# DLRM tower: more second-half tables looked up by one-hot matmul, one line's copy-out moved to VectorE, and the interaction matmul trimmed to its live rows

A Trainium2 kernel in raw Bass, reviewed for correctness before it was run.

## The reference

~~~python
import numpy as np
import jax
import jax.numpy as jnp
def _softmax(x, axis=-1):
    return jax.nn.softmax(x, axis=axis)
def _gelu(x):
    return jax.nn.gelu(x, approximate=True)
def _silu(x):
    return jax.nn.silu(x)
def _sigmoid(x):
    return jax.nn.sigmoid(x)
def _layernorm(x, axis=-1, eps=1e-05):
    m = jnp.mean(x, axis=axis, keepdims=True)
    v = jnp.var(x, axis=axis, keepdims=True)
    return (x - m) / jnp.sqrt(v + eps)
def _scatter_add(tgt, idx, src, axis=0):
    return tgt.at[idx].add(src)
def _segment_sum(src, seg, n):
    return jax.ops.segment_sum(src, seg, n)
kernel_name = 'mk_dlrm_tower_d1_rec_r8_fac55b'
def setup_inputs(seed: int=0):
    np.random.seed(seed)
    _w = jnp.asarray
    def _rec_inputs():
        import jax
        import jax.numpy as jnp
        _tk = jax.random.key(seed)
        ids = jnp.stack([jax.random.randint(jax.random.fold_in(_tk, 200 + f), (512,), 0, v, jnp.int32) for f, v in enumerate([12500, 1250, 125000, 1250, 12500, 12500, 1000, 1250, 1250, 1250, 12500, 1250, 1000, 1000, 1250, 12500, 1250, 1000, 12500, 1250, 1000, 1250, 1000, 1250, 1000, 12500])], axis=1)
        tbl_0 = 0.05 * jax.random.normal(jax.random.fold_in(_tk, 500 + 0), (12500, 128), jnp.float32)
        tbl_1 = 0.05 * jax.random.normal(jax.random.fold_in(_tk, 500 + 1), (1250, 128), jnp.float32)
        tbl_2 = 0.05 * jax.random.normal(jax.random.fold_in(_tk, 500 + 2), (125000, 128), jnp.float32)
        tbl_3 = 0.05 * jax.random.normal(jax.random.fold_in(_tk, 500 + 3), (1250, 128), jnp.float32)
        tbl_4 = 0.05 * jax.random.normal(jax.random.fold_in(_tk, 500 + 4), (12500, 128), jnp.float32)
        tbl_5 = 0.05 * jax.random.normal(jax.random.fold_in(_tk, 500 + 5), (12500, 128), jnp.float32)
        tbl_6 = 0.05 * jax.random.normal(jax.random.fold_in(_tk, 500 + 6), (1000, 128), jnp.float32)
        tbl_7 = 0.05 * jax.random.normal(jax.random.fold_in(_tk, 500 + 7), (1250, 128), jnp.float32)
        tbl_8 = 0.05 * jax.random.normal(jax.random.fold_in(_tk, 500 + 8), (1250, 128), jnp.float32)
        tbl_9 = 0.05 * jax.random.normal(jax.random.fold_in(_tk, 500 + 9), (1250, 128), jnp.float32)
        tbl_10 = 0.05 * jax.random.normal(jax.random.fold_in(_tk, 500 + 10), (12500, 128), jnp.float32)
        tbl_11 = 0.05 * jax.random.normal(jax.random.fold_in(_tk, 500 + 11), (1250, 128), jnp.float32)
        tbl_12 = 0.05 * jax.random.normal(jax.random.fold_in(_tk, 500 + 12), (1000, 128), jnp.float32)
        tbl_13 = 0.05 * jax.random.normal(jax.random.fold_in(_tk, 500 + 13), (1000, 128), jnp.float32)
        tbl_14 = 0.05 * jax.random.normal(jax.random.fold_in(_tk, 500 + 14), (1250, 128), jnp.float32)
        tbl_15 = 0.05 * jax.random.normal(jax.random.fold_in(_tk, 500 + 15), (12500, 128), jnp.float32)
        tbl_16 = 0.05 * jax.random.normal(jax.random.fold_in(_tk, 500 + 16), (1250, 128), jnp.float32)
        tbl_17 = 0.05 * jax.random.normal(jax.random.fold_in(_tk, 500 + 17), (1000, 128), jnp.float32)
        tbl_18 = 0.05 * jax.random.normal(jax.random.fold_in(_tk, 500 + 18), (12500, 128), jnp.float32)
        tbl_19 = 0.05 * jax.random.normal(jax.random.fold_in(_tk, 500 + 19), (1250, 128), jnp.float32)
        tbl_20 = 0.05 * jax.random.normal(jax.random.fold_in(_tk, 500 + 20), (1000, 128), jnp.float32)
        tbl_21 = 0.05 * jax.random.normal(jax.random.fold_in(_tk, 500 + 21), (1250, 128), jnp.float32)
        tbl_22 = 0.05 * jax.random.normal(jax.random.fold_in(_tk, 500 + 22), (1000, 128), jnp.float32)
        tbl_23 = 0.05 * jax.random.normal(jax.random.fold_in(_tk, 500 + 23), (1250, 128), jnp.float32)
        tbl_24 = 0.05 * jax.random.normal(jax.random.fold_in(_tk, 500 + 24), (1000, 128), jnp.float32)
        tbl_25 = 0.05 * jax.random.normal(jax.random.fold_in(_tk, 500 + 25), (12500, 128), jnp.float32)
        _rk = jax.random.fold_in(_tk, 7)
        r_dense_features = -0.000520686 + 1.00062 * jax.random.normal(jax.random.fold_in(_rk, 101), (512, 128), jnp.float32)
        W_top1 = 0.0405887 * jax.random.normal(jax.random.fold_in(_tk, 801), (607, 512), jnp.float32)
        W_top2 = 0.0441942 * jax.random.normal(jax.random.fold_in(_tk, 802), (512, 256), jnp.float32)
        W_top3 = 0.0625 * jax.random.normal(jax.random.fold_in(_tk, 803), (256, 1), jnp.float32)
        b_top1 = jnp.zeros((512,), jnp.float32)
        b_top2 = jnp.zeros((256,), jnp.float32)
        return (r_dense_features, ids, tbl_0, tbl_1, tbl_2, tbl_3, tbl_4, tbl_5, tbl_6, tbl_7, tbl_8, tbl_9, tbl_10, tbl_11, tbl_12, tbl_13, tbl_14, tbl_15, tbl_16, tbl_17, tbl_18, tbl_19, tbl_20, tbl_21, tbl_22, tbl_23, tbl_24, tbl_25, W_top1, b_top1, W_top2, b_top2, W_top3)
    r_dense_features, ids, tbl_0, tbl_1, tbl_2, tbl_3, tbl_4, tbl_5, tbl_6, tbl_7, tbl_8, tbl_9, tbl_10, tbl_11, tbl_12, tbl_13, tbl_14, tbl_15, tbl_16, tbl_17, tbl_18, tbl_19, tbl_20, tbl_21, tbl_22, tbl_23, tbl_24, tbl_25, W_top1, b_top1, W_top2, b_top2, W_top3 = _rec_inputs()
    def _L0_rec_setup():
        import jax, jax.numpy as jnp
        import numpy as np
        F = 26
        N = F + 1
        _TRIU_I, _TRIU_J = np.triu_indices(N, k=1)
        key = jax.random.key(seed)
        k1, k2 = jax.random.split(key)
        B, D = (2048, 128)
        dense_features = jax.random.normal(k1, (B, D), dtype=jnp.float32)
        sparse_features = jax.random.normal(k2, (B, F, D), dtype=jnp.float32)
        return {'dense_features': dense_features, 'sparse_features': sparse_features}
    _L0_rec_all = _L0_rec_setup()
    _L0_rec_in = {k: v for k, v in _L0_rec_all.items() if k in ()}
    del _L0_rec_all
    return {'r_dense_features': r_dense_features, 'ids': ids, 'tbl_0': tbl_0, 'tbl_1': tbl_1, 'tbl_2': tbl_2, 'tbl_3': tbl_3, 'tbl_4': tbl_4, 'tbl_5': tbl_5, 'tbl_6': tbl_6, 'tbl_7': tbl_7, 'tbl_8': tbl_8, 'tbl_9': tbl_9, 'tbl_10': tbl_10, 'tbl_11': tbl_11, 'tbl_12': tbl_12, 'tbl_13': tbl_13, 'tbl_14': tbl_14, 'tbl_15': tbl_15, 'tbl_16': tbl_16, 'tbl_17': tbl_17, 'tbl_18': tbl_18, 'tbl_19': tbl_19, 'tbl_20': tbl_20, 'tbl_21': tbl_21, 'tbl_22': tbl_22, 'tbl_23': tbl_23, 'tbl_24': tbl_24, 'tbl_25': tbl_25, 'W_top1': W_top1, 'b_top1': b_top1, 'W_top2': W_top2, 'b_top2': b_top2, 'W_top3': W_top3}
def reference(r_dense_features, ids, tbl_0, tbl_1, tbl_2, tbl_3, tbl_4, tbl_5, tbl_6, tbl_7, tbl_8, tbl_9, tbl_10, tbl_11, tbl_12, tbl_13, tbl_14, tbl_15, tbl_16, tbl_17, tbl_18, tbl_19, tbl_20, tbl_21, tbl_22, tbl_23, tbl_24, tbl_25, W_top1, b_top1, W_top2, b_top2, W_top3):
    import jax
    import jax.numpy as jnp
    def _L0_rec_ref(dense_features, sparse_features):
        import jax, jax.numpy as jnp
        import numpy as np
        F = 26
        N = F + 1
        _TRIU_I, _TRIU_J = np.triu_indices(N, k=1)
        combined = jnp.concatenate([dense_features[:, None, :], sparse_features], axis=1)
        interactions = jnp.einsum('bnd,bmd->bnm', combined, combined)
        interactions_flat = interactions[:, _TRIU_I, _TRIU_J]
        return jnp.concatenate([dense_features, interactions_flat], axis=1)
    e = jnp.stack([tbl_0[ids[:, 0]], tbl_1[ids[:, 1]], tbl_2[ids[:, 2]], tbl_3[ids[:, 3]], tbl_4[ids[:, 4]], tbl_5[ids[:, 5]], tbl_6[ids[:, 6]], tbl_7[ids[:, 7]], tbl_8[ids[:, 8]], tbl_9[ids[:, 9]], tbl_10[ids[:, 10]], tbl_11[ids[:, 11]], tbl_12[ids[:, 12]], tbl_13[ids[:, 13]], tbl_14[ids[:, 14]], tbl_15[ids[:, 15]], tbl_16[ids[:, 16]], tbl_17[ids[:, 17]], tbl_18[ids[:, 18]], tbl_19[ids[:, 19]], tbl_20[ids[:, 20]], tbl_21[ids[:, 21]], tbl_22[ids[:, 22]], tbl_23[ids[:, 23]], tbl_24[ids[:, 24]], tbl_25[ids[:, 25]]], axis=1)
    z = _L0_rec_ref(r_dense_features, e)
    z = z.reshape(z.shape[0], -1)
    h = jnp.concatenate([z, r_dense_features], axis=1)
    h = jnp.maximum(h @ W_top1 + b_top1, 0.0)
    h = jnp.maximum(h @ W_top2 + b_top2, 0.0)
    y = h @ W_top3
    return y
_drawn_inputs = setup_inputs
def setup_inputs(seed=0):
    import zlib
    import numpy as np
    out = dict(_drawn_inputs(seed))
    spreads = {'b_top1': (0.0, 0.1), 'b_top2': (0.0, 0.1)}
    factors = {}
    for name, (base, spread) in spreads.items():
        noise = np.random.default_rng([zlib.crc32(name.encode()), seed]).standard_normal(out[name].shape)
        drawn = base * np.exp(spread * noise) if base else spread * noise
        out[name] = jnp.asarray(drawn.astype(out[name].dtype))
    for name, factor in factors.items():
        out[name] = (out[name] * factor).astype(out[name].dtype)
    return out
~~~

## The kernel before

This version passed the check below.

~~~python
from contextlib import ExitStack
import concourse.bass as bass
from concourse import mybir
P = 128
ALU = mybir.AluOpType
ACT = mybir.ActivationFunctionType
F32 = mybir.dt.float32
F32R = mybir.dt.float32r
I32 = mybir.dt.int32
Q = 4
QP = P // Q
LINE = 4
SAMPLES = 4
SLOT = P
PARTS = 4
CHUNKS = 8
DVE_CHUNKS = (3, 6)
PICKED = (5, 6)
SPREAD = 4
RAW = 2
def dlrm_tower(nc, dense, ids, ids_by_table, tables, W1, b1, W2, b2, W3, out):
    B, D = dense.shape
    F = len(tables)
    N = F + 1
    H1 = W1.shape[1]
    H2 = W2.shape[1]
    TILES = B // P
    M1, M2 = H1 // P, H2 // P
    GROUPS = P // SAMPLES // PARTS
    HB = P // PARTS
    fit = [f for f in range(F) if tables[f].shape[0] <= CHUNKS * P and tables[f].shape[0] % CHUNKS == 0]
    A0, A = PICKED
    picked = fit[-A0:] + fit[-A:-A0]
    K = tables[picked[0]].shape[0] // CHUNKS
    assert all(tables[f].shape[0] == K * CHUNKS for f in picked)
    gathered_tables = [[f for f in range(F) if f not in picked[:n]] for n in PICKED]
    lines = []
    for t in range(TILES):
        features = [1 + f for f in gathered_tables[t * 2 // TILES]]
        first = LINE - 1 if t == 0 else LINE
        lines += [(t, features[:first])]
        lines += [(t, features[i:i + LINE]) for i in range(first, len(features), LINE)]
    assert TILES == LINE
    def line_of(t, i):
        return next(k for k in range(len(lines)) if lines[k][0] == t and 1 + gathered_tables[t * 2 // TILES][i] in lines[k][1])
    def lines_of(tiles):
        return sum(t < tiles for t, _ in lines)
    COPIES = 2
    AT = COPIES
    COLS = N - 1
    T4 = (COLS - COPIES) // Q
    assert D == P and N + COPIES <= QP and T4 * Q == COLS - COPIES
    assert W1.shape[0] == 2 * D + N * (N - 1) // 2
    def first_pair_row(j):
        return D + j * N - j * (j + 1) // 2
    def runs(features):
        found, i = [], 0
        while i < len(features):
            step = features[i + 1] - features[i] if i + 1 < len(features) else 1
            n = 1
            while i + n < len(features) and features[i + n] == features[i] + n * step:
                n += 1
            if n == 2 and step > 1 and i + 2 < len(features):
                n, step = 1, 1
            found.append((i, features[i], step, n))
            i += n
        return found
    HALF = B // 2
    picks = [(0, a) for a in range(A0)] + [(1, a) for a in range(A)]
    splits = {i: a for i, (h, a) in enumerate(picks) if h == 0 or a >= A0}
    TURN_AT = (0, 1, 3, 4)
    EARLY = 7
    def first_phase():
        line = 0
        for i in range(EARLY):
            yield "pick", i
            if i == 0:
                yield "turn_dense", 0
            if i in TURN_AT:
                yield "turn", line
                line += 1
        while line < lines_of(1):
            yield "turn", line
            line += 1
    def later_phases():
        line, pick = lines_of(1), EARLY
        for t in range(TILES):
            parts = [("interact", PARTS * t + i) for i in range(PARTS)]
            before = [("layer3", t - 1)] if t else []
            after = [("layer3", t)] if t == TILES - 1 else []
            first = ["pick"] if t == 0 else []
            work = [parts[0], *before, *first, parts[1], "pick", "turn", parts[2], "pick", "turn", parts[3],
                    "turn", ("layer1_low", t), "turn", ("layer1_high", t), "turn", "turn", ("layer2", t), *after]
            for w in work:
                if w == "pick":
                    if pick < len(picks) and (t > 0 or pick not in splits):
                        yield "pick", pick
                        pick += 1
                elif w == "turn":
                    if line < min(lines_of(t + 2), len(lines)):
                        yield "turn", line
                        line += 1
                else:
                    yield w
            assert line == min(lines_of(t + 2), len(lines))
    order = [*first_phase(), *later_phases()]
    def before(what, work):
        return sum(w == what for w, _ in order[:order.index(work)])
    pick_copied_by = ["act" if i % 2 else "dve" for i in range(len(picks))]
    with ExitStack() as ctx:
        def sb(name, shape, dt=F32):
            return ctx.enter_context(nc.sbuf_tensor(name, shape, dt))
        def psum(name, shape):
            return ctx.enter_context(nc.psum_tensor(name, shape, F32))
        def sem(name):
            return ctx.enter_context(nc.semaphore(name))
        ids_sb = sb("ids_sb", [P, TILES, F], I32)
        ids_spread = sb("ids_spread", [P, SPREAD, HALF], I32)
        dense_sb = sb("dense_sb", [P, TILES, D])
        rows = sb("rows", [P, 2, F - A0, D])
        raw = sb("raw", [K, RAW, CHUNKS, D])
        high = sb("high", [K, A, CHUNKS, D], F32R)
        low = sb("low", [K, A, CHUNKS, D], F32R)
        onehot = sb("onehot", [K, 2, CHUNKS, HALF], F32R)
        row_of = sb("row_of", [K, CHUNKS])
        minus_row_of = sb("minus_row_of", [K, CHUNKS])
        turned = sb("turned", [P, TILES, P, QP])
        pairs = sb("pairs", [P, T4, P])
        ident = sb("ident", [P, P])
        zero = sb("zero", [P, 1])
        w_pairs = sb("w_pairs", [P, T4, H1])
        w_dense = sb("w_dense", [P, 2, H1])
        w2 = sb("w2", [P, M1, H2])
        w3 = sb("w3", [P, M2])
        bias1 = sb("bias1", [P, M1])
        bias2 = sb("bias2", [P, M2])
        h1 = sb("h1", [P, M1, P])
        h2 = sb("h2", [P, M2, P])
        y = sb("y", [1, B])
        ps_turn = [psum(f"ps_turn{i}", [P, LINE, P]) for i in range(2)]
        ps_pairs = [psum(f"ps_pairs{i}", [P, GROUPS, SLOT]) for i in range(2)]
        ps_mlp = [psum(f"ps_mlp{i}", [P, LINE, P]) for i in range(2)]
        ps_h1 = [ps_mlp[0][:, 0, :], ps_mlp[0][:, 1, :], ps_mlp[1][:, 0, :], ps_pairs[0][:, 0, :]]
        ps_picked = [ps[:, 0:HALF // P, :] for ps in ps_mlp]
        ids0_loaded = sem("ids0_loaded")
        ids_loaded = sem("ids_loaded")
        dense_loaded = sem("dense_loaded")
        ident_zeroed = sem("ident_zeroed")
        constants_ready = sem("constants_ready")
        zero_ready = sem("zero_ready")
        gathered = [sem(f"gathered_{k}") for k in range(len(lines))]
        raw_loaded = [sem(f"raw_loaded_{i}") for i in range(RAW)]
        w_pairs_zeroed = sem("w_pairs_zeroed")
        w_pairs_loaded = sem("w_pairs_loaded")
        w_dense_loaded = sem("w_dense_loaded")
        w_dense_summed = sem("w_dense_summed")
        w2_loaded = sem("w2_loaded")
        small_loaded = sem("small_loaded")
        pads_zeroed = sem("pads_zeroed")
        ids_ready = [sem(f"ids_ready_{i}") for i in range(SPREAD)]
        high_ready = sem("high_ready")
        low_ready = sem("low_ready")
        onehot_dve = sem("onehot_dve")
        distance_act = sem("distance_act")
        onehot_act = sem("onehot_act")
        picked_ps = sem("picked_ps")
        picked_act = sem("picked_act")
        picked_dve = sem("picked_dve")
        turned_ps = sem("turned_ps")
        turned_sb = sem("turned_sb")
        pairs_ps = sem("pairs_ps")
        step0_act = sem("step0_act")
        step0_dve = sem("step0_dve")
        pairs_act = sem("pairs_act")
        pairs_dve = sem("pairs_dve")
        h1_ps = sem("h1_ps")
        h1_act = sem("h1_act")
        h1_dve = sem("h1_dve")
        h2_ps = sem("h2_ps")
        h2_act = sem("h2_act")
        h2_dve = sem("h2_dve")
        y_ps = sem("y_ps")
        y_ready = sem("y_ready")
        y_stored = sem("y_stored")
        def wait_picks(eng, n):
            for who, copied in (("act", picked_act), ("dve", picked_dve)):
                if who in pick_copied_by[:n]:
                    eng.wait_ge(copied, pick_copied_by[:n].count(who))
        def copy_turned(copy, k):
            t, features = lines[k]
            for i, f, step, n in runs(features):
                last = copy(turned[:, t, :, AT + f:AT + f + step * (n - 1) + 1:step],
                            ps_turn[(k + 1) % 2][:, i:i + n, :].rearrange("d n b -> d b n"))
            for c in range(COPIES):
                f = N - COPIES + c
                if f in features:
                    last = copy(turned[:, t, :, c], ps_turn[(k + 1) % 2][:, features.index(f), :])
            return last
        def copy_picked(copy, i):
            h, a = picks[i]
            f = 1 + picked[a]
            tiles = slice(h * HALF // P, (h + 1) * HALF // P)
            last = copy(turned[:, tiles, :, AT + f], ps_picked[i % 2])
            if f >= N - COPIES:
                last = copy(turned[:, tiles, :, f - (N - COPIES)], ps_picked[i % 2])
            return last
        def copy_pairs(copy, u, s, q):
            c = s * COLS + q
            b0 = u % PARTS * HB + s
            return copy(pairs[QP * q:QP * q + QP, :, b0:b0 + SAMPLES * (GROUPS - 1) + 1:SAMPLES]
                        .rearrange("i t g -> i g t"),
                        ps_pairs[u % 2][QP * s:QP * s + QP, :, c:c + Q * (T4 - 1) + 1:Q])
        def copy_last_pairs(copy, u, s):
            c = s * COLS + COLS - COPIES
            b0 = u % PARTS * HB + s
            return copy(pairs[0:COPIES, 0:COPIES, b0:b0 + SAMPLES * (GROUPS - 1) + 1:SAMPLES]
                        .rearrange("i t g -> i g t"),
                        ps_pairs[u % 2][QP * s:QP * s + COPIES, :, c:c + COPIES])
        block = ctx.enter_context(nc.Block())
        @block.sync
        def _(sp):
            def spread_ids(i):
                if i >= SPREAD:
                    sp.wait_ge(onehot_dve, 2 * (i - SPREAD + 1))
                    sp.wait_ge(distance_act, i - SPREAD + 1)
                h, a = picks[i]
                f = picked[a]
                sp.dma_start(ids_spread[:, i % SPREAD, :],
                             ids_by_table[f:f + 1, h * HALF:(h + 1) * HALF].to_broadcast([P, HALF]),
                             ).then_inc(ids_ready[i % SPREAD], 16)
            def load_raw(a):
                if a >= RAW:
                    sp.wait_ge(low_ready, a - RAW + 1)
                whole = K // 16 * 16
                table = tables[picked[a]].rearrange("(p c) d -> p c d", c=CHUNKS)
                for p0, p1 in ((0, whole), (whole, K)):
                    sp.dma_start(raw[p0:p1, a % RAW, :, :], table[p0:p1]).then_inc(raw_loaded[a % RAW], 16)
            sp.dma_start(ids_sb[:, 0, :], ids[0:P, :]).then_inc(ids0_loaded, 16)
            spread_ids(0)
            load_raw(0)
            sp.dma_start(ids_sb[:, 1:TILES, :],
                         ids[P:B, :].rearrange("(t p) f -> p t f", p=P)).then_inc(ids_loaded, 16)
            load_raw(1)
            spread_ids(1)
            sp.dma_start(dense_sb[:, :, :], dense.rearrange("(t p) d -> p t d", p=P)).then_inc(dense_loaded, 16)
            spread_ids(2)
            for a in range(RAW, A0):
                load_raw(a)
                spread_ids(a + 1)
            sp.dma_start(w_dense[:, 0, :], W1[0:D, :]).then_inc(w_dense_loaded, 16)
            sp.dma_start(w_dense[:, 1, :], W1[W1.shape[0] - D:W1.shape[0], :]).then_inc(w_dense_loaded, 16)
            sp.dma_start(w2[:, :, :], W2.rearrange("(k p) n -> p k n", p=P)).then_inc(w2_loaded, 16)
            sp.wait_ge(w_pairs_zeroed, 1)
            for j in range(COLS - COPIES):
                q, t4 = j % Q, j // Q
                r = first_pair_row(j)
                sp.dma_start(w_pairs[QP * q + AT + j + 1:QP * q + AT + N, t4, :],
                             W1[r:r + N - 1 - j, :]).then_inc(w_pairs_loaded, 16)
                if j % 4 == 0 and A0 + 1 + j // 4 < len(picks):
                    spread_ids(A0 + 1 + j // 4)
                    if A0 + j // 4 < A:
                        load_raw(A0 + j // 4)
            for c in range(COPIES):
                r = first_pair_row(COLS - COPIES + c)
                sp.dma_start(w_pairs[c:COPIES, c, :], W1[r:r + COPIES - c, :]).then_inc(w_pairs_loaded, 16)
            with nc.allow_non_contiguous_dma(reason="biases and the last weights, one value per partition"):
                sp.dma_start(bias1[:, :], b1.rearrange("(m p) -> p m", p=P)).then_inc(small_loaded, 16)
                sp.dma_start(bias2[:, :], b2.rearrange("(m p) -> p m", p=P)).then_inc(small_loaded, 16)
                sp.dma_start(w3[:, :], W3.rearrange("(m p) o -> p (m o)", p=P)).then_inc(small_loaded, 16)
            sp.wait_ge(y_ready, TILES)
            sp.dma_start(out.rearrange("b o -> o b"), y[:, :]).then_inc(y_stored, 16)
            sp.wait_ge(y_stored, 16)
        @block.gpsimd
        def _(pool):
            nc.gpsimd.memset(ident[:, :], 0.0).then_inc(ident_zeroed, 1)
            pool.wait_ge(ident_zeroed, 1)
            nc.gpsimd.affine_select(out=ident[:, :], in_=ident[:, :], compare_op=ALU.not_equal, fill=1.0,
                                    base=0, pattern=[[-1, P]], channel_multiplier=1).then_inc(constants_ready, 1)
            nc.gpsimd.iota(row_of[:, :], [[1, CHUNKS]], base=0, channel_multiplier=CHUNKS,
                           allow_small_or_imprecise_dtypes=True).then_inc(constants_ready, 1)
            nc.gpsimd.iota(minus_row_of[:, :], [[-1, CHUNKS]], base=0, channel_multiplier=-CHUNKS,
                           allow_small_or_imprecise_dtypes=True).then_inc(constants_ready, 1)
            for t in range(TILES):
                if t == 0:
                    pool.wait_ge(ids0_loaded, 16)
                if t == 1:
                    pool.wait_ge(ids_loaded, 16)
                if t >= 2:
                    pool.wait_ge(turned_ps, 1 + lines_of(t - 1))
                for i, f in enumerate(gathered_tables[t * 2 // TILES]):
                    pool.indirect_dma_start(
                        rows[:, t % 2, i, :], None, tables[f],
                        bass.IndirectOffsetOnAxis(ids_sb[:, t, f:f + 1], 0),
                    ).then_inc(gathered[line_of(t, i)], 16)
        @block.tensor
        def _(pe):
            def pick(i):
                h, a = picks[i]
                pe.wait_ge(high_ready, a + 1)
                pe.wait_ge(low_ready, a + 1)
                if n_layers := before("layer3", ("pick", i)):
                    pe.wait_ge(y_ready, n_layers)
                if i >= 2:
                    wait_picks(pe, i - 1)
                for c in range(CHUNKS):
                    if c == 0:
                        pe.wait_ge(onehot_dve, 2 * i + 1)
                    elif c == DVE_CHUNKS[0]:
                        pe.wait_ge(onehot_dve, 2 * i + 2)
                    elif c == DVE_CHUNKS[1]:
                        pe.wait_ge(onehot_act, i + 1)
                    for part in (high, low):
                        mm = pe.matmul(ps_picked[i % 2].rearrange("d t b -> d (t b)"), part[:, a, c, :],
                                       onehot[:, i % 2, c, :],
                                       start=(c == 0 and part is high), stop=(c == CHUNKS - 1 and part is low))
                mm.then_inc(picked_ps, 1)
            def turn_dense():
                pe.wait_ge(constants_ready, 1)
                pe.wait_ge(dense_loaded, 16)
                for t in range(TILES):
                    mm = pe.transpose(ps_turn[0][:, t, :], dense_sb[:, t, :], ident[:, :])
                mm.then_inc(turned_ps, 1)
            def turn(k):
                t, features = lines[k]
                pe.wait_ge(gathered[k], 16 * len(features))
                if k >= 1:
                    pe.wait_ge(turned_sb, k)
                for i, f in enumerate(features):
                    mm = pe.transpose(ps_turn[(k + 1) % 2][:, i, :],
                                      rows[:, t % 2, gathered_tables[t * 2 // TILES].index(f - 1), :], ident[:, :])
                mm.then_inc(turned_ps, 1)
            def interact(u):
                t, part = divmod(u, PARTS)
                if part == 0:
                    if t == 0:
                        pe.wait_ge(pads_zeroed, 1)
                    if t % (TILES // 2) == 0:
                        wait_picks(pe, len(picks) if t else A0)
                    pe.wait_ge(turned_sb, 1 + lines_of(t + 1))
                if u >= 2:
                    pe.wait_ge(pairs_act, u - 1)
                    pe.wait_ge(pairs_dve, u - 1)
                for g in range(GROUPS):
                    b0 = part * HB + SAMPLES * g
                    four = turned[:, t, b0:b0 + SAMPLES, :]
                    mm = pe.matmul(ps_pairs[u % 2][:, g, 0:SAMPLES * COLS], four.rearrange("d s n -> d (s n)"),
                                   four[:, :, AT:AT + COLS], start=True, stop=True)
                mm.then_inc(pairs_ps, 1)
            def layer1_low(t):
                if t == 0:
                    pe.wait_ge(w_dense_summed, 1)
                else:
                    pe.wait_ge(y_ready, t)
                wait_picks(pe, before("pick", ("layer1_low", t)))
                for m in range(M1):
                    if m == M1 - 1:
                        pe.wait_ge(pairs_act, PARTS * t + PARTS - 1)
                        pe.wait_ge(pairs_dve, PARTS * t + PARTS - 1)
                    pe.matmul(ps_h1[m], w_dense[:, 0, m * P:m * P + P], turned[:, t, :, AT],
                              start=(m != 1), stop=False, skip_group_check=True)
                if t == 0:
                    pe.wait_ge(w_pairs_loaded, 16 * COLS)
                pe.wait_ge(pairs_act, PARTS * (t + 1))
                pe.wait_ge(pairs_dve, PARTS * (t + 1))
                for m in range(0, M1 // 2):
                    layer1_pairs(m)
            def layer1_pairs(m):
                for t4 in range(T4):
                    mm = pe.matmul(ps_h1[m], w_pairs[:, t4, m * P:m * P + P], pairs[:, t4, :],
                                   start=False, stop=(t4 == T4 - 1), skip_group_check=True)
                if m > 0:
                    mm.then_inc(h1_ps, 1)
            def layer2(t):
                if t == 0:
                    pe.wait_ge(w2_loaded, 16)
                pe.wait_ge(h1_act, 2 * t + 1)
                for m in range(M2):
                    for k in range(M1):
                        if m == 0 and k == M1 - 2:
                            pe.wait_ge(h1_dve, t + 1)
                        if m == 0 and k == M1 - 1:
                            pe.wait_ge(h1_act, 2 * t + 2)
                        mm = pe.matmul(ps_mlp[m][:, 2, :], w2[:, k, m * P:m * P + P], h1[:, k, :],
                                       start=(k == 0), stop=(k == M1 - 1))
                    mm.then_inc(h2_ps, 1)
            def layer3(t):
                if t == 0:
                    pe.wait_ge(small_loaded, 48)
                pe.wait_ge(h2_act, t + 1)
                for k in range(M2):
                    if k == 1:
                        pe.wait_ge(h2_dve, t + 1)
                    mm = pe.matmul(ps_mlp[0][0:1, 3, :], w3[:, k:k + 1], h2[:, k, :],
                                   start=(k == 0), stop=(k == M2 - 1))
                mm.then_inc(y_ps, 1)
            for what, n in order:
                if what == "turn_dense":
                    turn_dense()
                elif what == "pick":
                    pick(n)
                elif what == "turn":
                    turn(n)
                elif what == "interact":
                    interact(n)
                elif what == "layer1_low":
                    layer1_low(n)
                elif what == "layer1_high":
                    for m in range(M1 // 2, M1):
                        layer1_pairs(m)
                elif what == "layer2":
                    layer2(n)
                else:
                    layer3(n)
        @block.scalar
        def _(act):
            def copy(dst, src):
                return nc.scalar.activation(dst, src, ACT.Copy)
            def split_high(a):
                act.wait_ge(raw_loaded[a % RAW], 32 * (a // RAW + 1))
                copy(high[:, a, :, :], raw[:, a % RAW, :, :]).then_inc(high_ready, 1)
            def onehot_rest(i):
                act.wait_ge(ids_ready[i % SPREAD], 16 * (i // SPREAD + 1))
                if i >= 2:
                    act.wait_ge(picked_ps, i - 1)
                for c in range(DVE_CHUNKS[1], CHUNKS):
                    last = nc.scalar.activation(onehot[:, i % 2, c, :], ids_spread[0:K, i % SPREAD, :],
                                                ACT.Abs, bias=minus_row_of[:, c:c + 1])
                last.then_inc(distance_act, 1)
                act.wait_ge(distance_act, i + 1)
                part = onehot[:, i % 2, DVE_CHUNKS[1]:CHUNKS, :]
                nc.scalar.activation(part, part.bitcast(F32), ACT.Relu, bias=1.0, scale=-1.0).then_inc(onehot_act, 1)
            act.wait_ge(zero_ready, 1)
            pads = turned[:, :, :, AT + N:QP].rearrange("d t b n -> d (t b) n")
            copy(pads, zero[:, :].unsqueeze(2).to_broadcast(list(pads.shape))).then_inc(pads_zeroed, 1)
            split_high(0)
            act.wait_ge(constants_ready, 3)
            onehot_rest(0)
            split_high(1)
            for what, n in order:
                if what == "turn_dense":
                    act.wait_ge(turned_ps, 1)
                    copy(turned[:, :, :, AT], ps_turn[0][:, :, :]).then_inc(turned_sb, 1)
                elif what == "pick":
                    if n + 2 in splits and n + 2 < A0:
                        split_high(splits[n + 2])
                    if n + 1 < len(picks) and n + 1 != EARLY:
                        onehot_rest(n + 1)
                    if pick_copied_by[n] == "act":
                        act.wait_ge(picked_ps, n + 1)
                        copy_picked(copy, n).then_inc(picked_act, 1)
                elif what == "turn":
                    act.wait_ge(turned_ps, n + 2)
                    copy_turned(copy, n).then_inc(turned_sb, 1)
                    if n + 1 == lines_of(1):
                        onehot_rest(EARLY)
                elif what == "interact":
                    act.wait_ge(pairs_ps, n + 1)
                    for s in range(0, SAMPLES // 2):
                        last = copy_pairs(copy, n, s, 0)
                    last.then_inc(step0_act, 1)
                    for s in range(0, SAMPLES // 2):
                        for q in range(1, Q):
                            copy_pairs(copy, n, s, q)
                    act.wait_ge(step0_act, n + 1)
                    for s in range(0, SAMPLES // 2):
                        last = copy_last_pairs(copy, n, s)
                    last.then_inc(pairs_act, 1)
                elif what == "layer1_low" and n == 0:
                    for a in range(A0, A):
                        split_high(a)
                elif what == "layer1_high":
                    if n == 0:
                        act.wait_ge(small_loaded, 48)
                    for ms, made in (((0, 1), 1), ((3,), 3)):
                        act.wait_ge(h1_ps, 3 * n + made)
                        for m in ms:
                            last = nc.scalar.activation(h1[:, m, :], ps_h1[m], ACT.Relu, bias=bias1[:, m:m + 1])
                        last.then_inc(h1_act, 1)
                elif what == "layer2":
                    act.wait_ge(h2_ps, M2 * n + 1)
                    nc.scalar.activation(h2[:, 0, :], ps_mlp[0][:, 2, :], ACT.Relu,
                                         bias=bias2[:, 0:1]).then_inc(h2_act, 1)
        @block.vector
        def _(dve):
            def copy(dst, src):
                return nc.vector.tensor_copy(dst, src)
            def split_low(a):
                dve.wait_ge(high_ready, a + 1)
                nc.vector.tensor_tensor(low[:, a, :, :], raw[:, a % RAW, :, :], high[:, a, :, :].bitcast(F32),
                                        ALU.subtract).then_inc(low_ready, 1)
            def onehot_first(i):
                dve.wait_ge(ids_ready[i % SPREAD], 16 * (i // SPREAD + 1))
                if i >= 2:
                    dve.wait_ge(picked_ps, i - 1)
                c0 = 0
                for c1 in DVE_CHUNKS:
                    n = [K, c1 - c0, HALF]
                    nc.vector.tensor_tensor(onehot[:, i % 2, c0:c1, :],
                                            ids_spread[0:K, i % SPREAD, :].unsqueeze(1).to_broadcast(n),
                                            row_of[:, c0:c1].unsqueeze(2).to_broadcast(n),
                                            ALU.is_equal).then_inc(onehot_dve, 1)
                    c0 = c1
            nc.vector.memset(zero[:, :], 0.0).then_inc(zero_ready, 1)
            nc.vector.memset(w_pairs[:, :, :], 0.0).then_inc(w_pairs_zeroed, 1)
            dve.wait_ge(constants_ready, 3)
            onehot_first(0)
            split_low(0)
            for what, n in order:
                if what == "pick":
                    if n + 1 in splits and n + 1 < A0:
                        split_low(splits[n + 1])
                    if n + 1 < len(picks):
                        onehot_first(n + 1)
                    if pick_copied_by[n] == "dve":
                        dve.wait_ge(picked_ps, n + 1)
                        copy_picked(copy, n).then_inc(picked_dve, 1)
                    if n == EARLY - 1:
                        dve.wait_ge(w_dense_loaded, 32)
                        nc.vector.tensor_tensor(w_dense[:, 0, :], w_dense[:, 0, :], w_dense[:, 1, :],
                                                ALU.add).then_inc(w_dense_summed, 1)
                elif what == "interact":
                    dve.wait_ge(pairs_ps, n + 1)
                    for s in range(SAMPLES // 2, SAMPLES):
                        last = copy_pairs(copy, n, s, 0)
                    last.then_inc(step0_dve, 1)
                    for s in range(SAMPLES // 2, SAMPLES):
                        for q in range(1, Q):
                            copy_pairs(copy, n, s, q)
                    dve.wait_ge(step0_dve, n + 1)
                    for s in range(SAMPLES // 2, SAMPLES):
                        last = copy_last_pairs(copy, n, s)
                    last.then_inc(pairs_dve, 1)
                elif what == "layer1_low" and n == 0:
                    for a in range(A0, A):
                        split_low(a)
                elif what == "layer1_high":
                    if n == 0:
                        dve.wait_ge(small_loaded, 48)
                    dve.wait_ge(h1_ps, 3 * n + 2)
                    nc.vector.tensor_scalar(h1[:, 2, :], ps_h1[2], bias1[:, 2:3], 0.0,
                                            ALU.add, ALU.max).then_inc(h1_dve, 1)
                elif what == "layer2":
                    dve.wait_ge(h2_ps, M2 * n + 2)
                    nc.vector.tensor_scalar(h2[:, 1, :], ps_mlp[1][:, 2, :], bias2[:, 1:2], 0.0,
                                            ALU.add, ALU.max).then_inc(h2_dve, 1)
                elif what == "layer3":
                    dve.wait_ge(y_ps, n + 1)
                    copy(y[:, n * P:n * P + P], ps_mlp[0][0:1, 3, :]).then_inc(y_ready, 1)
_TABLES = 26
_INS = (["r_dense_features", "ids"] + [f"tbl_{i}" for i in range(_TABLES)]
        + ["W_top1", "b_top1", "W_top2", "b_top2", "W_top3"])
def kernel(**inputs):
    import numpy as _np
    import concourse.bacc as _bacc
    from concourse import mybir as _mybir
    from concourse.bass_utils import run_bass_kernel_spmd as _run
    nc = _bacc.Bacc("TRN2", target_bir_lowering=False, num_devices=1)
    arrays, args = {}, {}
    for name in _INS:
        a = _np.ascontiguousarray(inputs[name])
        arrays[f"in_{name}_dram"] = a
        args[name] = nc.dram_tensor(f"in_{name}_dram", a.shape, _mybir.dt.from_np(a.dtype), kind="ExternalInput").ap()
    a = _np.ascontiguousarray(_np.asarray(inputs["ids"]).T)
    arrays["in_ids_by_table_dram"] = a
    args["ids_by_table"] = nc.dram_tensor("in_ids_by_table_dram", a.shape, _mybir.dt.from_np(a.dtype),
                                          kind="ExternalInput").ap()
    out = nc.dram_tensor("out_dram", (inputs["ids"].shape[0], 1), _mybir.dt.float32, kind="ExternalOutput").ap()
    dlrm_tower(nc, args["r_dense_features"], args["ids"], args["ids_by_table"], [args[f"tbl_{i}"] for i in range(_TABLES)],
               args["W_top1"], args["b_top1"], args["W_top2"], args["b_top2"], args["W_top3"], out)
    r = _run(nc, [arrays], core_ids=[0])
    return r.results[0]["out_dram"]
~~~

## The change

The change moves more of the second half-batch's embedding lookups off the indirect DMAs and onto one-hot matmuls, by raising `PICKED` from `(5, 6)` to `(5, 8)`. It hands the copy-out of tile 0's last gathered line to VectorE, splitting `turned_sb` into `turned_act` and `turned_dve`, so that ScalarE reaches its next one-hot sooner. The interaction matmul drops its trailing pad rows through `ROWS`, and `pairs` is zeroed once so that the rows no longer copied still hold zeros.

~~~diff
--- before.py
+++ after.py
@@ -14,9 +14,9 @@
 SLOT = P
 PARTS = 4
 CHUNKS = 8
 DVE_CHUNKS = (3, 6)
-PICKED = (5, 6)
+PICKED = (5, 8)
 SPREAD = 4
 RAW = 2
 def dlrm_tower(nc, dense, ids, ids_by_table, tables, W1, b1, W2, b2, W3, out):
     B, D = dense.shape
@@ -46,8 +46,9 @@
     def lines_of(tiles):
         return sum(t < tiles for t, _ in lines)
     COPIES = 2
     AT = COPIES
+    ROWS = (SAMPLES - 1) * QP + AT + N
     COLS = N - 1
     T4 = (COLS - COPIES) // Q
     assert D == P and N + COPIES <= QP and T4 * Q == COLS - COPIES
     assert W1.shape[0] == 2 * D + N * (N - 1) // 2
@@ -105,8 +106,9 @@
             assert line == min(lines_of(t + 2), len(lines))
     order = [*first_phase(), *later_phases()]
     def before(what, work):
         return sum(w == what for w, _ in order[:order.index(work)])
+    LAST_LINE = lines_of(1) - 1
     pick_copied_by = ["act" if i % 2 else "dve" for i in range(len(picks))]
     with ExitStack() as ctx:
         def sb(name, shape, dt=F32):
             return ctx.enter_context(nc.sbuf_tensor(name, shape, dt))
@@ -149,8 +151,9 @@
         constants_ready = sem("constants_ready")
         zero_ready = sem("zero_ready")
         gathered = [sem(f"gathered_{k}") for k in range(len(lines))]
         raw_loaded = [sem(f"raw_loaded_{i}") for i in range(RAW)]
+        pairs_zeroed = sem("pairs_zeroed")
         w_pairs_zeroed = sem("w_pairs_zeroed")
         w_pairs_loaded = sem("w_pairs_loaded")
         w_dense_loaded = sem("w_dense_loaded")
         w_dense_summed = sem("w_dense_summed")
@@ -166,9 +169,10 @@
         picked_ps = sem("picked_ps")
         picked_act = sem("picked_act")
         picked_dve = sem("picked_dve")
         turned_ps = sem("turned_ps")
-        turned_sb = sem("turned_sb")
+        turned_act = sem("turned_act")
+        turned_dve = sem("turned_dve")
         pairs_ps = sem("pairs_ps")
         step0_act = sem("step0_act")
         step0_dve = sem("step0_dve")
         pairs_act = sem("pairs_act")
@@ -185,8 +189,12 @@
         def wait_picks(eng, n):
             for who, copied in (("act", picked_act), ("dve", picked_dve)):
                 if who in pick_copied_by[:n]:
                     eng.wait_ge(copied, pick_copied_by[:n].count(who))
+        def wait_lines(eng, n):
+            eng.wait_ge(turned_act, 1 + n - (n > LAST_LINE))
+            if n > LAST_LINE:
+                eng.wait_ge(turned_dve, 1)
         def copy_turned(copy, k):
             t, features = lines[k]
             for i, f, step, n in runs(features):
                 last = copy(turned[:, t, :, AT + f:AT + f + step * (n - 1) + 1:step],
@@ -206,11 +214,12 @@
             return last
         def copy_pairs(copy, u, s, q):
             c = s * COLS + q
             b0 = u % PARTS * HB + s
-            return copy(pairs[QP * q:QP * q + QP, :, b0:b0 + SAMPLES * (GROUPS - 1) + 1:SAMPLES]
+            n = QP if s < SAMPLES - 1 else AT + N
+            return copy(pairs[QP * q:QP * q + n, :, b0:b0 + SAMPLES * (GROUPS - 1) + 1:SAMPLES]
                         .rearrange("i t g -> i g t"),
-                        ps_pairs[u % 2][QP * s:QP * s + QP, :, c:c + Q * (T4 - 1) + 1:Q])
+                        ps_pairs[u % 2][QP * s:QP * s + n, :, c:c + Q * (T4 - 1) + 1:Q])
         def copy_last_pairs(copy, u, s):
             c = s * COLS + COLS - COPIES
             b0 = u % PARTS * HB + s
             return copy(pairs[0:COPIES, 0:COPIES, b0:b0 + SAMPLES * (GROUPS - 1) + 1:SAMPLES]
@@ -323,9 +332,9 @@
             def turn(k):
                 t, features = lines[k]
                 pe.wait_ge(gathered[k], 16 * len(features))
                 if k >= 1:
-                    pe.wait_ge(turned_sb, k)
+                    wait_lines(pe, k - 1)
                 for i, f in enumerate(features):
                     mm = pe.transpose(ps_turn[(k + 1) % 2][:, i, :],
                                       rows[:, t % 2, gathered_tables[t * 2 // TILES].index(f - 1), :], ident[:, :])
                 mm.then_inc(turned_ps, 1)
@@ -335,16 +344,17 @@
                     if t == 0:
                         pe.wait_ge(pads_zeroed, 1)
                     if t % (TILES // 2) == 0:
                         wait_picks(pe, len(picks) if t else A0)
-                    pe.wait_ge(turned_sb, 1 + lines_of(t + 1))
+                    wait_lines(pe, lines_of(t + 1))
                 if u >= 2:
                     pe.wait_ge(pairs_act, u - 1)
                     pe.wait_ge(pairs_dve, u - 1)
                 for g in range(GROUPS):
                     b0 = part * HB + SAMPLES * g
                     four = turned[:, t, b0:b0 + SAMPLES, :]
-                    mm = pe.matmul(ps_pairs[u % 2][:, g, 0:SAMPLES * COLS], four.rearrange("d s n -> d (s n)"),
+                    mm = pe.matmul(ps_pairs[u % 2][0:ROWS, g, 0:SAMPLES * COLS],
+                                   four.rearrange("d s n -> d (s n)")[:, 0:ROWS],
                                    four[:, :, AT:AT + COLS], start=True, stop=True)
                 mm.then_inc(pairs_ps, 1)
             def layer1_low(t):
                 if t == 0:
@@ -431,16 +441,17 @@
                 nc.scalar.activation(part, part.bitcast(F32), ACT.Relu, bias=1.0, scale=-1.0).then_inc(onehot_act, 1)
             act.wait_ge(zero_ready, 1)
             pads = turned[:, :, :, AT + N:QP].rearrange("d t b n -> d (t b) n")
             copy(pads, zero[:, :].unsqueeze(2).to_broadcast(list(pads.shape))).then_inc(pads_zeroed, 1)
+            copy(pairs[:, :, :], zero[:, :].unsqueeze(2).to_broadcast([P, T4, P])).then_inc(pairs_zeroed, 1)
             split_high(0)
             act.wait_ge(constants_ready, 3)
             onehot_rest(0)
             split_high(1)
             for what, n in order:
                 if what == "turn_dense":
                     act.wait_ge(turned_ps, 1)
-                    copy(turned[:, :, :, AT], ps_turn[0][:, :, :]).then_inc(turned_sb, 1)
+                    copy(turned[:, :, :, AT], ps_turn[0][:, :, :]).then_inc(turned_act, 1)
                 elif what == "pick":
                     if n + 2 in splits and n + 2 < A0:
                         split_high(splits[n + 2])
                     if n + 1 < len(picks) and n + 1 != EARLY:
@@ -448,13 +459,15 @@
                     if pick_copied_by[n] == "act":
                         act.wait_ge(picked_ps, n + 1)
                         copy_picked(copy, n).then_inc(picked_act, 1)
                 elif what == "turn":
-                    act.wait_ge(turned_ps, n + 2)
-                    copy_turned(copy, n).then_inc(turned_sb, 1)
-                    if n + 1 == lines_of(1):
+                    if n != LAST_LINE:
+                        act.wait_ge(turned_ps, n + 2)
+                        copy_turned(copy, n).then_inc(turned_act, 1)
+                    if n == LAST_LINE - 1:
                         onehot_rest(EARLY)
                 elif what == "interact":
+                    act.wait_ge(pairs_zeroed, 1)
                     act.wait_ge(pairs_ps, n + 1)
                     for s in range(0, SAMPLES // 2):
                         last = copy_pairs(copy, n, s, 0)
                     last.then_inc(step0_act, 1)
@@ -513,13 +526,16 @@
                         onehot_first(n + 1)
                     if pick_copied_by[n] == "dve":
                         dve.wait_ge(picked_ps, n + 1)
                         copy_picked(copy, n).then_inc(picked_dve, 1)
-                    if n == EARLY - 1:
-                        dve.wait_ge(w_dense_loaded, 32)
-                        nc.vector.tensor_tensor(w_dense[:, 0, :], w_dense[:, 0, :], w_dense[:, 1, :],
-                                                ALU.add).then_inc(w_dense_summed, 1)
+                elif what == "turn" and n == LAST_LINE:
+                    dve.wait_ge(turned_ps, n + 2)
+                    copy_turned(copy, n).then_inc(turned_dve, 1)
+                    dve.wait_ge(w_dense_loaded, 32)
+                    nc.vector.tensor_tensor(w_dense[:, 0, :], w_dense[:, 0, :], w_dense[:, 1, :],
+                                            ALU.add).then_inc(w_dense_summed, 1)
                 elif what == "interact":
+                    dve.wait_ge(pairs_zeroed, 1)
                     dve.wait_ge(pairs_ps, n + 1)
                     for s in range(SAMPLES // 2, SAMPLES):
                         last = copy_pairs(copy, n, s, 0)
                     last.then_inc(step0_dve, 1)
~~~

## The check

The check is the build for the chip, then a run in the instruction-level simulator with its race detector on. The run must end, and the outputs must be finite and agree with the reference within bounds. The ways it can end:

A. it passes
B. a data race: two accesses to the same memory (SBUF, PSUM or DRAM) that nothing orders, a PSUM bank conflict among them
C. a semaphore race: a wait that different increments can meet, or an increment or clear that is not ordered with a wait and can change what the wait sees
D. deadlock or hang: instructions wait on each other for ever, whether the build finds the cycle, the simulator stops, or the run times out
E. NaN or inf turns up in an output or on the way
F. wrong values: finite, but they differ from the reference by more than the check allows
G. a read of memory that was never written or still holds another tile's data, or an access out of bounds
H. the build refuses the kernel: no space, an operand or instruction that the hardware rules do not allow, or a check of the builder such as low-precision accumulation
I. the chip stops the program with an error

## The review, before the run

**Table selection, the riskiest edit.** `fit` keeps tables of at most `CHUNKS * P` = 1024 rows whose row count divides by 8. Only the 1000-row tables qualify: 6, 12, 13, 17, 20, 22 and 24, which is seven.

With `A0, A = 5, 8`, `fit[-A0:]` is [13, 17, 20, 22, 24]. `fit[-A:-A0]` is `fit[-8:-5]`; Python clamps the start and gives [6, 12]. So `picked` has 7 entries while `A` is 8. The assert only checks the row counts of entries that exist, so it passes.

`picks` is built from `range(A)` and has 13 entries, the last being (1, 7). In the sync program, `load_raw(A0 + j // 4)` runs at j = 0, 4 and 8, for a = 5, 6 and 7. `load_raw(7)` evaluates `tables[picked[7]]`, a list index out of range while the program is being built. `copy_picked` for pick 12 would hit the same index.

**SBUF space.** In bytes per partition:
- `turned` 65536, `high` and `low` 32768 each (24576 before), `rows` 21504, `onehot` 16384.
- `w_pairs` 12288, `raw` 8192, and 4096 each for `ids_spread`, `w_dense` and `w2`.
- `pairs` 3072; 2048 each for `dense_sb`, `h1` and `y`; `h2` 1024; `ident` 512; `ids_sb` 416; small tensors about 100.

The sum is 212,996 before any padding. The Trainium skill's SBUF page puts usable space at about 208 KiB, which is 212,992. The old version stood at 196,612. The allocation of `y`, the last tensor, may therefore be refused even before the bad index is reached. Either way the build stops.

**Schedule, were it to build.** `later_phases` issues picks 7–9 in tile 0, 10–11 in tile 1, and 12 in tile 2 after `interact` 8. `interact(8)` already waits for `len(picks)` = 13 picks, so TensorE would wait for work it has not issued. `spread_ids` also stops at index 11 (j = 20), leaving pick 12 without ids. These are real hangs, but they come after the build.

**Checked and sound:**
- Line counts: 21 features give 6 lines in each of tiles 0 and 1; 19 give 5 in each of tiles 2 and 3. Six "turn" places per tile satisfy the `assert line == ...`.
- `wait_lines(n)`: `LAST_LINE` is 5. For n ≤ 5 it needs dense plus n lines from ScalarE. For n ≥ 6 it needs one fewer from ScalarE plus `turned_dve` 1. This matches the old `turned_sb` counts.
- `ps_turn` reuse: line 5 uses bank 0. Line 7, the next on it, waits `wait_lines(pe, 6)`, which includes `turned_dve`.
- `onehot_rest(EARLY)` now follows line 4. It still comes after pick 6's ScalarE work and keeps its own `picked_ps` wait.
- The `w_dense` sum still precedes `interact` on VectorE, and layer 1 waits on `w_dense_summed`.
- `ROWS` = 96 + 29 = 125. `copy_pairs` for s = 3 reads PSUM partitions 96–124, so nothing unwritten is read.
- `pairs` is zeroed on ScalarE, and both copying engines wait on `pairs_zeroed`. The skipped rows stay zero and meet zero weights in `w_pairs`.
- Numerics: the high/low split and the accumulation order are unchanged.

The place that deserves the least trust is `PICKED = (5, 8)` against a seven-entry `fit`.

Chances: A 2%, B 1%, C 1%, D 3%, E 0.5%, F 0.5%, G 2%, H 89%, I 1%.

Forecast: H

## The result

The version was refused by the build.

~~~text
AssertionError: ran out of SBUF while allocating tensor y (dt.float32[1, 512]); need 2048B, have 1792B (base=227552, top=229344)
  line 584, in kernel: dlrm_tower(nc, args["r_dense_features"], args["ids"], args["ids_by_table"], [args[f"tbl_{i}"] for i in range(_TABLES)],
  line 141, in dlrm_tower: y = sb("y", [1, B])
  line 114, in sb: return ctx.enter_context(nc.sbuf_tensor(name, shape, dt))
~~~

## The repair

A later version passed the same check. Against the failing version:

~~~diff
--- before.py
+++ after.py
@@ -15,7 +15,7 @@
 PARTS = 4
 CHUNKS = 8
 DVE_CHUNKS = (3, 6)
-PICKED = (5, 8)
+PICKED = (5, 7)
 SPREAD = 4
 RAW = 2
 def dlrm_tower(nc, dense, ids, ids_by_table, tables, W1, b1, W2, b2, W3, out):
@@ -70,7 +70,7 @@
     picks = [(0, a) for a in range(A0)] + [(1, a) for a in range(A)]
     splits = {i: a for i, (h, a) in enumerate(picks) if h == 0 or a >= A0}
     TURN_AT = (0, 1, 3, 4)
-    EARLY = 7
+    EARLY = 8
     def first_phase():
         line = 0
         for i in range(EARLY):
~~~

## Which parts matter

Each of these was run through the same check:

- only the part of the repair at lines 18 to 18 (from `PICKED = (5, 8)`) of the failing version: passed the check
- only the part of the repair at lines 73 to 73 (from `EARLY = 7`) of the failing version: was refused by the build, as before

## Why

The cause is one constant, `PICKED = (5, 8)`. It sets `A` to 8, and `A` sizes two buffers: `high = sb("high", [K, A, CHUNKS, D], F32R)` and `low` beside it. One table slot takes 8 · 128 · 4 = 4096 bytes per partition in each. Going from 6 to 8 therefore adds 2 · 2 · 4096 = 16,384 bytes.

The tensors are allocated in code order, and `y = sb("y", [1, B])` is the last one in SBUF. The sizes by shape of everything before it sum to 210,948 bytes per partition. The tool reports `base=227552` at that point, which is 16,604 bytes more. 16,384 of those bytes match the 16 KiB DMA-descriptor scratch that the Trainium skill's SBUF page describes. Rounding `zero`, `w3`, `bias1` and `bias2` up to 32 bytes each would account for 92 more. The last 128 are not explained by anything shown.

From base to top there remain 229,344 − 227,552 = 1792 bytes. `y` has one partition of 512 fp32 values, but it needs its 2048 bytes of column space all the same. It is 256 bytes short, by the two figures in the message.

The same constant has a second fault, which this build never reached. `fit` holds only the seven tables of 1000 rows. `fit[-A:-A0]` is `fit[-8:-5]`, whose start Python clamps, so `picked` has 7 entries while `picks` runs over `range(8)`. The `assert all(...)` looks only at the entries that exist, so it passes. `load_raw(A0 + j // 4)` reaches `load_raw(7)` at j = 8, where `tables[picked[7]]` has no element. That code stands in the sync program, after all the allocations. Beyond that, pick 12 would get no `spread_ids`, and it would be issued only after `interact(8)` had waited for all 13 picks. Both are read from the code and not run.

The runs of parts decide the repair. `PICKED = (5, 7)` alone passed; `EARLY = 8` alone was refused as before. With `A = 7`, `high` and `low` shrink by 8192 bytes together. By the same accounting that leaves 9984 bytes where `y` needs 2048.

Seven also equals the number of qualifying tables. It makes 12 picks: `spread_ids` issues indices 0 to 11, and the schedule places the last picks in tile 1, ahead of `interact(8)`. So the line cures the overflow and the unreached faults together; it does not merely silence the check.

`EARLY` decides how many picks go into `first_phase`. It sizes no buffer and has nothing to do with the refusal. The rest of the change (`ROWS`, the split into `turned_act` and `turned_dve`, the zeroing of `pairs`) passed the check unaltered once the constant was 7.

The evidence does not settle what the build would have said at `A = 8` with enough SBUF. An index error is the expectation from the code.

## On a chip

The program never reaches a chip, because the build stops at an allocation. The limit rests on the chip's memory: the Trainium skill's SBUF page gives 224 KiB of physical SRAM per partition, of which the reserved descriptor scratch leaves about 208 KiB usable, and this version's tensors sum to 212,996 bytes against about 212,800.

## The review in hindsight

The forecast was right, and the deciding step was following `PICKED` into everything that `A` sizes. The byte table in the review gives 212,996 and names `y` as the allocation that might be refused, which is where the build stopped.

The flaw is the order. The review put `tables[picked[7]]` first and said only that `y` "may therefore be refused even before the bad index is reached". Code order settles which comes first once space is short: every `sb(...)` call stands above `@block.sync`, where `load_raw` is.

Some hedge was fair, because the page's figure is approximate and the unpadded sum was only 4 bytes above it. It could have been a weaker one: no tensor is freed before the end, and any padding could only add to the sum. The index fault is well argued but remains not run.

## What to carry to other kernels

When a constant that sizes buffers goes up, sum all the tensors per partition again, count a one-partition tensor at its full row, and compare with the usable figure rather than the full 224 KiB. Two more slots in each of two buffers were enough here to push out a 2 KiB tensor allocated last. When a change bundles one such constant with many edits to the schedule, work the constant out first: where all the tensors are allocated before the engine programs are written, as here, the build can stop for space before it reaches those programs.
